# Multi-adapter LoRA gated FFN followed by a codebook-quantised low-rank weight layer

A Trainium2 kernel in raw Bass, and a series of changes to it. Each change is traced through the code, then its result is given.

The kernel handles four groups of 512 tokens in two phases: `ffn` computes a gated FFN with per-sequence adapters, and `second` multiplies its result by an effective weight built on the side. The sync queue streams weights and activations, the scalar engine rounds each tile to a high part, the vector engine forms the low part, and the tensor engine sums three products in PSUM. Between those units the vector engine runs 71 `steps` for each of seven weight pieces per group: it adds an adapter product, compares against `thr` into `q_mask` slots, and picks codes with `copy_predicated` in two chains. The bank `q_ps` holds both the product written by `delta` and the code table `code_ps`. Pool loads the inputs of each piece and stores `q_acc`; counting semaphores such as `q_step`, `q_loaded`, `delta_done` and `piece_stored`, some with starting credits, order everything.

## The inputs

The reference program's inputs, by name, type and shape:

~~~text
x: float32 [32, 64, 1024]
itok_B_2_6: int32 [32]
condB_codebook: float32 [32]
L0_cond_W_gate: float32 [2752, 1024]
L0_cond_W_up: float32 [2752, 1024]
L0_cond_W_down: float32 [1024, 2752]
L0_cond_A_gate: float32 [1, 16, 16, 1024]
L0_cond_B_gate: float32 [1, 16, 2752, 16]
L0_cond_A_up: float32 [1, 16, 16, 1024]
L0_cond_B_up: float32 [1, 16, 2752, 16]
L0_cond_A_down: float32 [1, 16, 16, 2752]
L0_cond_B_down: float32 [1, 16, 1024, 16]
L1_cond_weight: float32 [1024, 1024]
L1_cond_scale_log: float32 [1024, 8, 1]
L1_cond_lora_A: float32 [64, 1024]
L1_cond_lora_B: float32 [1024, 64]
~~~

## The kernel

This version passes the check below. Parts that the changes do not touch are left out, as marked.

~~~python
import concourse.bass as bass
from concourse import mybir
from contextlib import ExitStack
F32 = mybir.dt.float32
F32R = mybir.dt.float32r
I32 = mybir.dt.int32
U8 = mybir.dt.uint8
ALU = mybir.AluOpType
ACT = mybir.ActivationFunctionType
AX = mybir.AxisListType
P = 128
BATCH, SEQ, H = 32, 64, 1024
F = 2752
RANK, NADAPT = 16, 16
LRANK = 64
NCODE = 32
TG = 512
NG = BATCH * SEQ // TG
BG = TG // SEQ
NPAIR = BG // 2
KT = H // P
NT = F // P
FREST = F - NT * P
FT = NT + 1
FC = 3
HT = H // P
UNIT = KT * P
U_A, U_P = 0, 2
U_M = U_P + 2 * NT
U_AD = U_M + 1
U_D = U_AD + FC
U_FFN = U_D + FC * HT
SLOTS = 4
LN_B = FT + HT
PIECES = [(256 * i, 256) for i in range(5)] + [(1280, 384), (1664, 384)]
QCOLS = sum(w for _, w in PIECES)
QW = max(w for _, w in PIECES)
NQ = len(PIECES) * NG
assert QCOLS * NG == KT * H and U_FFN % SLOTS == 0
NPIECE = len(PIECES)
BUFFERS = 2
MID = NCODE // 2
QSTEPS = 5 + 2 * (NCODE - 1) + 4
HALF = float(0.5)
LOG2E = 1.4426950408889634
LN2_HI, LN2_LO = 0.693359375, -2.12194440e-4
EXP_POLY = [1.9875691500e-4, 1.3981999507e-3, 8.3334519073e-3, 4.1665795894e-2, 1.6666665459e-1,
            5.0000001201e-1]
ROUND = 12582912.0
def build(nc, x_in, idx_in, code_in, w_in, agu_in, bgu_in, ad_in, bd_in, qw_in, slog_in, qa_in, qb_in,
          mask_gu_in, mask_d_in, out):
    ctx = ExitStack()
    with ctx:
        def sb(name, shape, dt=F32):
            return ctx.enter_context(nc.sbuf_tensor(name, shape, dt))
        def sem(name):
            return ctx.enter_context(nc.semaphore(name))
        def dram(name, shape):
            return nc.dram_tensor(name, shape, F32, kind="Internal").ap()
# ... lines 60 to 81 left out
        gated = sb("gated", [P, 2, TG])
        x1 = sb("x1", [P, 2, TG])
        x_raw = sb("x_raw", [P, 2, TG])
        q_w = sb("q_w", [P, QW])
        q_scale = sb("q_scale", [P, QW])
        q_recip = sb("q_recip", [P, QW])
        q_delta = sb("q_delta", [P, QW])
        q_acc = sb("q_acc", [P, QW])
        q_acc2 = sb("q_acc2", [P, QW])
        q_mask = sb("q_mask", [P, 6, QW], U8)
        q_a = sb("q_a", [LRANK, P])
        q_b = sb("q_b", [LRANK, QW])
        code = sb("code", [P, NCODE])
        small = sb("small", [P, NCODE])
        amax = sb("amax", [P, 1])
        thr = sb("thr", [P, NCODE + 1])
        idx_raw = sb("idx_raw", [1, BATCH], I32)
        idx_f = sb("idx_f", [1, 2, BATCH])
        idx = sb("idx", [1, BATCH], I32)
        def f32(ap):
            return ap.bitcast(F32)
        def bank(name):
            return ctx.enter_context(nc.psum_tensor(name, [P, TG], F32))
        gate_ps = [bank("gate_ps0"), bank("gate_ps1")]
        up_ps = [bank("up_ps0"), bank("up_ps1")]
        t_ps = bank("t_ps")
        out_ps = [bank("out_ps0"), bank("out_ps1")]
        q_ps = bank("q_ps")
        code_ps = q_ps[:, QW:QW + NCODE]
        idx_loaded, code_loaded, masks_loaded = sem("idx_loaded"), sem("code_loaded"), sem("masks_loaded")
        slog_loaded, scale_stored = sem("slog_loaded"), sem("scale_stored")
        a_gathered, b_gathered, d_gathered = sem("a_gathered"), sem("b_gathered"), sem("d_gathered")
        w_loaded = [sem("w_loaded0"), sem("w_loaded1")]
        x_loaded = [sem("x_loaded0"), sem("x_loaded1")]
        b_loaded, q_loaded = sem("b_loaded"), sem("q_loaded")
        w_rounded, w_split = sem("w_rounded"), sem("w_split")
        x_rounded, x_split = sem("x_rounded"), sem("x_split")
        b_rounded, b_split = sem("b_rounded"), sem("b_split")
        silu_done, act_rounded = sem("silu_done"), sem("act_rounded")
        prod_done, act_split, evac_done = sem("prod_done"), sem("act_split"), sem("evac_done")
        t_masked_s, t_rounded_s, t_rest_s = sem("t_masked_s"), sem("t_rounded_s"), sem("t_rest_s")
        t_hi_placed, t_lo_placed = sem("t_hi_placed"), sem("t_lo_placed")
        xsum_done = sem("xsum_done")
        x1_stored, x1_free = sem("x1_stored"), sem("x1_free")
# ... lines 126 to 129 left out
        def loop(engine, end):
            return nc.Fori(0, end, engines=[engine.engine], hint_back_edge=True)
        block = ctx.enter_context(nc.Block())
        @block.sync
        def _(sp):
            def wait(semaphore, value):
                sp.wait_ge(semaphore, value)
                sp.nop(nofuse=True)
            def load_unit(c, half, src):
                if half is not None:
                    wait(w_split, half * 2 + (c - 1))
                sp.dma_start(w_raw[:, c % 2, :], src).then_inc(w_loaded[c % 2], 16)
            def a_gu(g, s):
                return agu_g[bass.ds(g, 1), s, :, :, :, :].rearrange("a p m b n -> (a p) (m b n)")
            def a_d(g, s):
                return ad_g[bass.ds(g, 1), s, :, :, :].rearrange("a p b n -> (a p) (b n)")
            def w_eff(o):
                return weff_d[:, :, o * P:(o + 1) * P]
            def load_x(m, j, src):
                if not isinstance(m, int) or m >= 2:
                    wait(x_split, m - 1)
                sp.dma_start(x_raw[:, j % 2, :], src[:, j, :]).then_inc(x_loaded[j % 2], 16)
            def load_b(n, src, width):
                wait(b_split, n + 1)
                for c in range(3):
                    sp.dma_start(b_raw[32 * c:32 * c + 32, :, 0:width], src).then_inc(b_loaded, 16)
            def adapter(g, b):
                return bass.ds(sp.value_load(idx[0:1, bass.ds(g * BG + b, 1)], min_val=0, max_val=NADAPT - 1), 1)
            def gather_a(g, s, b, one):
                sp.dma_start(agu_g[bass.ds(g, 1), bass.ds(s, 1), :, :, b, :].rearrange("a s p m n -> (a s p) m n"),
                             agu_in[one, :, :, :].rearrange("a p m n -> (a p) m n")).then_inc(a_gathered, 16)
            def gather_b(g, s, b, one):
                rows, pair = slice(b % 2 * RANK, b % 2 * RANK + RANK), bass.ds(s * 2 + b // 2, 1)
                sp.dma_start(bgu_g[bass.ds(g, 1), :, rows, pair, :].rearrange("a t k c n -> (a t) (k c) n"),
                             bgu_in[one, :, :, :].rearrange("a t k n -> (a t) k n")).then_inc(b_gathered, 16)
            def gather_d(g, s, b, one):
                rows, pair = slice(b % 2 * RANK, b % 2 * RANK + RANK), bass.ds(s * 2 + b // 2, 1)
                sp.dma_start(ad_g[bass.ds(g, 1), :, :, bass.ds(s * 4 + b, 1), :].rearrange("a t p b n -> (a t) p (b n)"),
                             ad_in[one, :, :, :].rearrange("a t p n -> (a t) p n")).then_inc(d_gathered, 16)
                sp.dma_start(bd_g[bass.ds(g, 1), :, rows, pair, :].rearrange("a t k c n -> (a t) (k c) n"),
                             bd_in[one, :, :, :].rearrange("a t k n -> (a t) k n")).then_inc(d_gathered, 16)
            sp.dma_start(idx_raw[:, :], idx_in).then_inc(idx_loaded, 16)
            for j in range(2):
                load_x(j, j, x_in[0, :, :, :])
            wait(idx_ready, 1)
            for b in range(BG):
                gather_a(0, b // 4, b % 4, adapter(0, b))
            for b in range(BG):
                gather_b(0, b // 4, b % 4, adapter(0, b))
            wait(a_gathered, 16 * BG)
            for s in range(2):
                load_unit(U_A + s, None, a_gu(0, s))
# ... lines 182 to 187 left out
            def b_source(g, n):
                if n < FT:
                    return bgu_g[bass.ds(g, 1), n, :, :, :].rearrange("a r c n -> (a r) c n")
                return bd_g[bass.ds(g, 1), n - FT, :, :, :].rearrange("a r c n -> (a r) c n")
            def ffn(g, last):
                half = g * (U_FFN // 2)
                def before(c):
                    if 5 <= c <= 5 + 2 * NT and c % 2 == 1:
                        q = (c - 5) // 2
                        load_b(g * LN_B + q, b_source(g, q), 2 * P)
                    if 52 <= c <= 73 and (c - 52) % 3 == 0:
                        n = FT + (c - 52) // 3
                        load_b(g * LN_B + n, b_source(g, n), P)
                    if 50 <= c <= 71 and (c - 50) % 3 == 0:
                        j = (c - 50) // 3
                        if last:
                            if j == 0:
                                wait(x1_stored, 16 * HT)
                            load_x((g + 1) * KT + j, j, x1_d[0, :, :, :])
                        else:
                            load_x((g + 1) * KT + j, j, x_in[bass.ds(g + 1, 1), :, :, :].rearrange("a p k n -> (a p) k n"))
# ... lines 209 to 222 left out
                unit(4)
                wait(b_gathered, (g + 1) * (16 * BG))
                unit(5)
                wait(d_gathered, (g + 1) * (2 * 16 * BG))
                with loop(sp, 2) as i:
                    for k in range(16):
# ... lines 229 to 241 left out
                if not last:
                    wait(a_gathered, (g + 2) * (16 * BG))
                for c in range(U_FFN, U_FFN + SLOTS):
                    if last:
                        wait_w_eff(c - U_FFN)
                    unit(c)
            def wait_w_eff(o):
                after = sum(at % H >= (o + 1) * P for at, _ in PIECES[-2:])
                wait(weff_stored, 16 * (NQ - after))
            def second(g, last):
                half = NG * (U_FFN // 2) + g * (HT // 2)
                m = (NG + 1) * KT + g * KT
                if not last:
                    wait(x1_stored, (g + 2) * (16 * HT))
                    src = x1_d[bass.ds(g + 1, 1), :, :, :].rearrange("a p k n -> (a p) k n")
                    load_x(m, 0, src)
                    load_x(m + 1, 1, src)
                for c in range(SLOTS, HT):
                    wait_w_eff(c)
                    load_unit(c, half, w_eff(c))
                if not last:
                    for c in range(SLOTS):
                        load_unit(HT + c, half, w_eff(c))
                    for j in range(2, KT):
                        load_x(m + j, j, src)
            with loop(sp, NG - 1) as g:
                ffn(g, False)
            ffn(NG - 1, True)
            with loop(sp, NG - 1) as g:
                second(g, False)
            second(NG - 1, True)
        @block.gpsimd
        def _(pool):
            def wait(semaphore, value):
                pool.wait_ge(semaphore, value)
                pool.nop(nofuse=True)
            pool.sem_inc(x1_free, BUFFERS)
            pool.sem_inc(piece_stored, 1)
            pool.dma_start(code[:, :], code_in[0:1, :].to_broadcast([P, NCODE])).then_inc(code_loaded, 16)
            pool.dma_start(q_scale[:, 0:KT * H // P], slog_in).then_inc(slog_loaded, 16)
            pool.dma_start(mask_gu[:, :], mask_gu_in).then_inc(masks_loaded, 16)
            pool.dma_start(mask_d[:, :], mask_d_in).then_inc(masks_loaded, 16)
            wait(scale_ready, 1)
            pool.dma_start(scale_d[0, :, :], q_scale[:, 0:KT * H // P]).then_inc(scale_stored, 16)
            pool.dma_start(scale_d[1, :, :], q_recip[:, 0:KT * H // P]).then_inc(scale_stored, 16)
            wait(scale_stored, 32)
            scale_row = scale_d.rearrange("a p n -> a (p n)")
            weff_flat = weff_d.rearrange("p k n -> p (k n)")
            def load_piece(g, i):
                at, width = PIECES[i]
                pos = bass.ds(g * QCOLS + at, width)
                pool.dma_start(q_a[:, :], qa_in[:, bass.ds(g * 8 + at // 256, 1), :].rearrange("r a n -> r (a n)")).then_inc(q_loaded, 16)
                pool.dma_start(q_b[:, 0:width], qb_in[:, at:at + width]).then_inc(q_loaded, 16)
                pool.dma_start(q_w[:, 0:width], qw_in[:, pos]).then_inc(q_loaded, 16)
                for r, buffer in ((1, q_recip), (0, q_scale)):
                    pool.dma_start(buffer[:, 0:width], scale_row[r:r + 1, pos].to_broadcast([P, width])).then_inc(q_loaded, 16)
            def store_x1(n, j, dst):
                wait(evac_done, n + 1 + BUFFERS)
                pool.dma_start(dst, x1[:, j % 2, :]).then_inc(x1_stored, 16)
                wait(x1_stored, n * 16 + 16)
                pool.sem_inc(x1_free, 1)
            def piece(g, last, i):
                n, (at, width) = g * NPIECE + i, PIECES[i]
                wait(q_step, n * QSTEPS + (QSTEPS + 1))
                if i + 1 < NPIECE:
                    load_piece(g, i + 1)
                elif not last:
                    load_piece(g + 1, 0)
                pool.dma_start(weff_flat[:, bass.ds(g * QCOLS + at, width)], q_acc[:, 0:width]).then_inc(weff_stored, 16)
                wait(weff_stored, n * 16 + 16)
                pool.sem_inc(piece_stored, 1)
            def ffn(g, last):
                for i in range(5):
                    piece(g, last, i)
                for j in range(HT):
                    store_x1(g * HT + j, j, x1_d[bass.ds(g, 1), :, j, :].rearrange("a p n -> (a p) n"))
                    if j % 4 == 3:
                        piece(g, last, 5 + j // 4)
            def second(g):
                for o in range(HT):
                    store_x1(NG * HT + g * HT + o, o, out[bass.ds(g, 1), o, :, :].rearrange("a p n -> (a p) n"))
# ... lines 323 to 326 left out
            with loop(pool, NG) as g:
                second(g)
            wait(x1_stored, 16 * 2 * NG * HT)
        @block.scalar
        def _(act):
            def copy(dst, src):
                return nc.scalar.activation(dst, src, ACT.Copy)
            def round_unit(c, half):
                act.wait_ge(w_loaded[c % 2], 16 * (half + (c // 2 + 1)))
                copy(w_hi[:, c % SLOTS, :], w_raw[:, c % 2, :]).then_inc(w_rounded, 1)
            def round_x(m, j, half, evac):
                act.wait_ge(x_loaded[j % 2], 16 * (half + (j // 2 + 1)))
                if evac:
                    act.wait_ge(evac_done, m - KT + 1 + BUFFERS)
                return copy(x_hi[:, j:j + 1, :] if isinstance(j, int) else x_hi[:, j, :], x_raw[:, j % 2:j % 2 + 1, :])
            def round_b(n, width):
                act.wait_ge(b_loaded, n * 48 + 48)
                copy(b_stack[:, :, 0:width], b_raw[:, :, 0:width]).then_inc(b_rounded, 1)
            def place_t(n, half_rows, dst):
                act.wait_ge(t_masked_s, n + 1)
                copy(t_rounded[:, :], t_masked[:, :]).then_inc(t_rounded_s, 1)
                act.wait_ge(t_rounded_s, n + 1)
                parts = [(c, m, p) for c in range(2) for m in range(2) for p in range(2)]
                for c, m, p in parts:
                    rows = slice(32 * (2 * m + p), 32 * (2 * m + p) + 32)
                    last = copy(dst(slice(32 * c, 32 * c + 32), m, p), f32(t_source(rows, half_rows, m, p)))
                last.then_inc(t_hi_placed, 1)
            def t_source(rows, both_sets, m, p):
                if both_sets:
                    return t_rounded[rows, :].rearrange("r (s p n) -> r s p n", s=2, p=2)[:, :, p, :]
                return t_rounded[rows, (2 * m + p) * P:(2 * m + p + 1) * P]
            def gu_dst(rows, m, p):
                return t_gu[rows, m, :, :].rearrange("r (s p) n -> r s p n", s=2)[:, :, p, :]
            def d_dst(rows, m, p):
                return t_d[rows, 2 * m + p, :]
            def silu_pair(q, k):
                act.wait_ge(act_split, q + 1)
                nc.scalar.activation(gated[:, k % 2, :], gate_ps[k % 2][:, :], ACT.Silu).then_inc(silu_done, 1)
            def round_act(q, k, dst):
                act.wait_ge(prod_done, q + 1 + BUFFERS)
                copy(dst, gated[:, k % 2:k % 2 + 1, :]).then_inc(act_rounded, 1)
# ... lines 368 to 375 left out
            def ffn(g):
                base, half = g * U_FFN, g * (U_FFN // 2)
                def done(v):
                    act.wait_ge(unit_done, base + (v + 1))
# ... lines 380 to 413 left out
                with loop(act, 2) as it:
                    for k in range(12):
                        act.wait_ge(unit_done, base + it * 12 + (U_D + 1 + k))
                        if k % 3 == 0:
                            round_b(g * LN_B + it * 4 + (FT + k // 3), P)
                        if k % 3 == 2:
                            j = it * 4 + k // 3
                            act.wait_ge(x_loaded[(k // 3) % 2], 16 * ((g + 1) * 4 + it * 2 + (k // 3 // 2 + 1)))
                            act.wait_ge(evac_done, g * HT + j + (1 + BUFFERS))
                            copy(x_hi[:, bass.ds(j, 1), :], x_raw[:, (k // 3) % 2:(k // 3) % 2 + 1, :]).then_inc(x_rounded, 1)
                        round_unit(52 + k, half + it * 6)
            def second(g, last):
                base, half = NG * U_FFN + g * HT, NG * (U_FFN // 2) + g * (HT // 2)
                m = (NG + 1) * KT + g * KT
                for v in range(HT):
                    if v == HT - 1 and not last:
                        for k in range(KT - 1):
                            act.wait_ge(x_used, g * (KT - 1) + (k + 1))
                            round_x(m + k, k, (NG + 1) * 4 + g * 4, True).then_inc(x_rounded, 1)
                    act.wait_ge(unit_done, base + (v + 1))
                    if v == HT - 1 and not last:
                        round_x(m + v, v, (NG + 1) * 4 + g * 4, True).then_inc(x_rounded, 1)
                    if v < HT - SLOTS or not last:
                        round_unit(SLOTS + v, half)
# ... lines 438 to 441 left out
            second(NG - 1, True)
        @block.vector
        def _(dve):
            def step(n, ins):
                ins.then_inc(setup_step, 1)
                dve.wait_ge(setup_step, n)
            for credited in (prod_done, act_split, evac_done):
                dve.sem_inc(credited, BUFFERS)
            dve.sem_inc(b_split, 1)
            dve.sem_inc(q_step, 1)
            dve.wait_ge(idx_loaded, 16)
            n = 0
            chain = []
            fa, fb = idx_f[:, 0, :], idx_f[:, 1, :]
            chain.append(lambda: nc.vector.tensor_copy(fa, idx_raw[:, :]))
            chain.append(lambda: nc.vector.tensor_scalar(fb, fa, 0.0, float(NADAPT), ALU.is_lt, ALU.mult))
            chain.append(lambda: nc.vector.tensor_tensor(fa, fa, fb, ALU.add))
            chain.append(lambda: nc.vector.tensor_scalar(fb, fa, 0.0, float(NADAPT - 1), ALU.max, ALU.min))
            for n, make in enumerate(chain):
                step(n + 1, make())
            nc.vector.tensor_copy(idx[:, :], fb).then_inc(idx_ready, 1)
            def split_unit(c, u):
                dve.wait_ge(w_rounded, u + 1)
                nc.vector.tensor_tensor(w_lo[:, c % SLOTS, :], w_raw[:, c % 2, :], f32(w_hi[:, c % SLOTS, :]),
                                        ALU.subtract).then_inc(w_split, 1)
            def split_x(m, j, at):
                dve.wait_ge(x_rounded, m + 1)
                nc.vector.tensor_tensor(x_lo[:, at, :], x_raw[:, j % 2:j % 2 + 1, :], f32(x_hi[:, at, :]),
                                        ALU.subtract).then_inc(x_split, 1)
            def split_b(n, width):
                rows = slice(2 * RANK, 4 * RANK)
                dve.wait_ge(b_rounded, n + 1)
                nc.vector.tensor_tensor(b_stack[rows, :, 0:width], b_raw[rows, :, 0:width],
                                        f32(b_stack[rows, :, 0:width]), ALU.subtract).then_inc(b_split, 1)
            for j in range(2):
                split_x(j, j, slice(j, j + 1))
# ... lines 478 to 503 left out
            for make in chain:
                n += 1
                step(n, make())
            nc.vector.tensor_copy(code_ps, code[:, :]).then_inc(code_ready, 1)
            dve.wait_ge(slog_loaded, 16)
            w = KT * H // P
            sx, sn, sr, sp_ = q_scale[:, 0:w], q_scale[:, w:2 * w], q_scale[:, 2 * w:3 * w], q_scale[:, 3 * w:4 * w]
            s1, s2 = q_w[:, 0:w], q_w[:, w:2 * w]
            STT = nc.vector.scalar_tensor_tensor
# ... lines 513 to 540 left out
            def piece_steps(n, width):
                delta, w, acc = q_delta[:, 0:width], q_w[:, 0:width], q_acc[:, 0:width]
                steps = []
                def add(make, after=None, before=None):
                    at = len(steps)
                    need = at if after is None else after
                    def run():
                        if before:
                            before()
                        if need > 0:
                            dve.wait_ge(q_step, n * QSTEPS + (need + 1))
                        make().then_inc(q_step, 1)
                    steps.append(run)
                def inputs():
                    dve.wait_ge(q_loaded, n * 80 + 80)
                    dve.wait_ge(delta_done, n + 1)
                add(lambda: nc.vector.tensor_scalar(delta, q_ps[:, 0:width], HALF, None, ALU.mult), before=inputs)
                add(lambda: nc.vector.tensor_tensor(w, w, delta, ALU.add))
                add(lambda: nc.vector.tensor_tensor(w, w, q_recip[:, 0:width], ALU.mult))
                add(lambda: nc.vector.tensor_copy(q_acc2[:, 0:width], code[:, MID:MID + 1].to_broadcast([P, width])),
                    after=0)
                add(lambda: nc.vector.tensor_copy(acc, code[:, 0:1].to_broadcast([P, width])), after=0,
                    before=lambda: dve.wait_ge(piece_stored, n + 1))
                chains = ((acc, 0), (q_acc2[:, 0:width], MID))
                def above(chain, i, after):
                    first = chains[chain][1]
                    add(lambda: nc.vector.tensor_scalar(q_mask[:, 2 * (i % 3) + chain, 0:width], w,
                                                        thr[:, first + i + 1:first + i + 2], None, ALU.is_gt), after=after)
                def take(chain, i, before=None):
                    target, first = chains[chain]
                    code_of = code_ps[:, first + i + 1:first + i + 2]
                    add(lambda: nc.vector.copy_predicated(target, q_mask[:, 2 * (i % 3) + chain, 0:width],
                                                          code_of.to_broadcast([P, width])), after=0, before=before)
                def settle():
                    at = len(steps)
                    def run():
                        dve.wait_ge(q_step, n * QSTEPS + (at + 1))
                        dve.nop(nofuse=True)
                    return run
                above(0, 0, len(steps))
                above(1, 0, 0)
                for i in range(MID - 1):
                    if i + 1 < MID - 1:
                        above(0, i + 1, 0)
                        above(1, i + 1, len(steps) - 1)
                        take(0, i)
                    else:
                        take(0, i, settle())
                    take(1, i)
                add(lambda: nc.vector.tensor_scalar(q_mask[:, 2 * ((MID - 1) % 3), 0:width], w,
                                                    thr[:, MID:MID + 1], None, ALU.is_gt))
                add(lambda: nc.vector.copy_predicated(acc, q_mask[:, 2 * ((MID - 1) % 3), 0:width],
                                                      q_acc2[:, 0:width]), after=0, before=settle())
                add(lambda: nc.vector.tensor_tensor(acc, acc, w, ALU.subtract))
                add(lambda: nc.vector.tensor_tensor(acc, acc, w, ALU.add))
                add(lambda: nc.vector.tensor_tensor(acc, acc, q_scale[:, 0:width], ALU.mult))
                add(lambda: nc.vector.tensor_tensor(acc, acc, delta, ALU.add))
                assert len(steps) == QSTEPS
                return steps
            def share(steps, k, of):
                for run in steps[QSTEPS * k // of:QSTEPS * (k + 1) // of]:
                    run()
            def place_t(n, mask, src, dst, pairs):
                nc.vector.tensor_tensor(t_masked[:, :].rearrange("p (a n) -> p a n", a=pairs),
                                        t_ps[:, :].rearrange("p (a n) -> p a n", a=pairs), mask,
                                        ALU.mult).then_inc(t_masked_s, 1)
                dve.wait_ge(t_rounded_s, n + 1)
                nc.vector.tensor_tensor(t_masked[:, :], t_masked[:, :], f32(t_rounded[:, :]),
# ... lines 609 to 615 left out
            LO = slice(4 * RANK, 6 * RANK)
            def place_gu(g):
                place_t(2 * g, mask_gu[:, :].rearrange("p (a n) -> p a n", a=1).to_broadcast([P, 2, TG // 2]),
                        lambda rows, m, p: t_masked[rows, :].rearrange("r (s p n) -> r s p n", s=2, p=2)[:, :, p, :],
                        lambda m, p: t_gu[LO, m, :, :].rearrange("r (s p) n -> r s p n", s=2)[:, :, p, :], 2)
            def place_d(g):
                place_t(2 * g + 1, mask_d[:, :].rearrange("p (a n) -> p a n", a=1),
                        lambda rows, m, p: t_masked[rows, (2 * m + p) * P:(2 * m + p + 1) * P],
                        lambda m, p: t_d[LO, 2 * m + p, :], 1)
            def product(q, k):
                dve.wait_ge(silu_done, q + 1)
                nc.vector.tensor_tensor(gated[:, k % 2, :], gated[:, k % 2, :], up_ps[k % 2][:, :],
                                        ALU.mult).then_inc(prod_done, 1)
            def split_act(q, k, at):
                dve.wait_ge(act_rounded, q + 1)
                nc.vector.tensor_tensor(act_lo[:, at, :], gated[:, k % 2:k % 2 + 1, :], f32(act_hi[:, at, :]),
                                        ALU.subtract).then_inc(act_split, 1)
            def residual(n, j, at):
                dve.wait_ge(x1_free, n + 1)
                nc.vector.tensor_tensor(x1[:, j % 2:j % 2 + 1, :], f32(x_hi[:, at, :]), f32(x_lo[:, at, :]),
                                        ALU.add).then_inc(xsum_done, 1)
            def evacuate(n, j):
                dve.wait_ge(xsum_done, n + 1)
                nc.vector.tensor_tensor(x1[:, j % 2, :], x1[:, j % 2, :], out_ps[j % 2][:, :],
                                        ALU.add).then_inc(evac_done, 1)
            dve.wait_ge(masks_loaded, 32)
            def ffn(g):
                base = g * U_FFN
                def done(v):
                    dve.wait_ge(unit_done, base + (v + 1))
# ... lines 646 to 651 left out
                with loop(dve, 5) as i:
                    steps = piece_steps(g * NPIECE + i, 256)
                    for k in range(8):
                        dve.wait_ge(unit_done, base + i * 8 + (3 + k))
                        if k % 2 == 1:
                            q = i * 4 + k // 2
                            product(g * FT + q, k // 2)
                            split_b(g * LN_B + q + 1, 2 * P)
                            split_act(g * FT + q, k // 2, bass.ds(q, 1))
                        split_unit(6 + k, base + i * 8 + (6 + k))
                        if k >= 2:
                            share(steps, k - 2, 6)
                done(42)
                split_unit(46, base + 46)
                done(43)
                product(g * FT + 20, 0)
                split_b(g * LN_B + 21, 2 * P)
                split_act(g * FT + 20, 0, slice(20, 21))
                split_unit(47, base + 47)
                done(44)
                dve.wait_ge(silu_done, g * FT + 22)
                nc.vector.tensor_tensor(gated[0:FREST, 1, :], gated[FREST:P, 1, :], gate_ps[1][FREST:P, :],
                                        ALU.mult).then_inc(prod_done, 1)
                dve.wait_ge(act_rounded, g * FT + 22)
                nc.vector.tensor_tensor(act_lo[0:FREST, NT, :], gated[0:FREST, 1, :],
# ... lines 677 to 684 left out
                with loop(dve, 2) as it:
                    steps = piece_steps(g * NPIECE + it + 5, PIECES[5][1])
                    for k in range(12):
                        j = it * 4 + k // 3
                        if k % 3 == 2:
                            residual(g * HT + j, k // 3, bass.ds(j, 1))
                        dve.wait_ge(unit_done, base + it * 12 + (U_D + 1 + k))
                        if k % 3 == 0:
                            split_b(g * LN_B + FT + j, P)
                        if k % 3 == 2:
                            evacuate(g * HT + j, k // 3)
                            split_x((g + 1) * KT + j, k // 3, bass.ds(j, 1))
                        split_unit(52 + k, base + it * 12 + (52 + k))
                        if k >= 3:
                            share(steps, k - 3, 9)
            def second(g, last):
                base = NG * U_FFN + g * HT
                m = (NG + 1) * KT + g * KT
                for v in range(HT):
                    n = NG * HT + g * HT + v
                    if v == HT - 1 and not last:
                        for k in range(KT - 1):
                            split_x(m + k, k, slice(k, k + 1))
                    residual(n, v, slice(v, v + 1))
                    dve.wait_ge(unit_done, base + (v + 1))
                    evacuate(n, v)
                    if v == HT - 1 and not last:
                        split_x(m + v, v, slice(v, v + 1))
                    if v < HT - SLOTS or not last:
                        split_unit(SLOTS + v, base + SLOTS + v)
# ... lines 715 to 720 left out
        def _(pe):
            mm = nc.tensor.matmul
            def three(out_ap, w_hi_ap, w_lo_ap, m_hi, m_lo, start, stop=False):
                mm(out_ap, w_hi_ap, m_hi, start=start, stop=False)
                mm(out_ap, w_hi_ap, m_lo, start=False, stop=False)
                return mm(out_ap, w_lo_ap, m_hi, start=False, stop=stop)
            def unit(slot, out_ap, moving, start=True, stop=False, tiles=KT, wait=None, mark=None):
                for k in range(tiles):
                    if wait:
                        wait(k)
                    m_hi, m_lo = moving(k)
                    n = m_hi.shape[0]
                    cols = slice(k * P, (k + 1) * P)
                    last = three(out_ap, w_hi[0:n, slot, cols], w_lo[0:n, slot, cols], m_hi, m_lo,
                                 start and k == 0, stop and k == tiles - 1)
                    if mark:
                        mark(k, last)
                return last
            def x_moving(k):
                return x_hi[:, k, :], x_lo[:, k, :]
            def lora(out_tile, b_ap, t_ap, stop=True):
                for pair in range(NPAIR):
                    last = mm(out_tile[:, pair * P:(pair + 1) * P], b_ap[:, pair, :], t_ap[:, pair, :],
                              start=False, stop=stop and pair == NPAIR - 1)
                return last
            def delta(n, width):
                pe.wait_ge(q_loaded, n * 80 + 80)
                mm(q_ps[:, 0:width], q_a[:, :], q_b[:, 0:width], start=True, stop=True).then_inc(delta_done, 1)
            def pair(base, c, q, k, n_b, first=None):
                pe.wait_ge(w_split, base + c + 1)
                pe.wait_ge(prod_done, q + 1)
                unit(c % SLOTS, gate_ps[k % 2][:, :], x_moving)
                pe.wait_ge(b_split, n_b + 2)
                if first is not None:
                    pe.wait_ge(t_hi_placed, 2 * first + 1)
                    pe.wait_ge(t_lo_placed, 2 * first + 1)
                lora(gate_ps[k % 2], b_stack[:, :, 0:P], t_gu[:, 0, :, :]).then_inc(unit_done, 1)
            def pair_up(base, c, k):
                pe.wait_ge(w_split, base + c + 1)
                unit(c % SLOTS, up_ps[k % 2][:, :], x_moving)
                lora(up_ps[k % 2], b_stack[:, :, P:2 * P], t_gu[:, 1, :, :]).then_inc(unit_done, 1)
            def ffn(g):
                base = g * U_FFN
                for s in range(2):
                    pe.wait_ge(w_split, base + s + 1)
                    cols = slice(s * TG // 2, (s + 1) * TG // 2)
                    for k in range(KT):
                        if s == 0:
                            pe.wait_ge(x_split, g * KT + (k + 1))
                        last = three(t_ps[:, cols], w_hi[:, s, k::KT], w_lo[:, s, k::KT], x_hi[:, k, cols],
                                     x_lo[:, k, cols], k == 0, k == KT - 1)
                    last.then_inc(unit_done, 1)
                with loop(pe, 5) as i:
                    for k in range(8):
                        if k == 3:
                            delta(g * NPIECE + i, 256)
                        if k % 2 == 0:
                            pair(base + i * 8, 2 + k, g * FT + i * 4 + k // 2, k // 2, g * LN_B + i * 4 + k // 2,
                                 g if k == 0 else None)
                        else:
                            pair_up(base + i * 8, 2 + k, k // 2)
                pair(base, 42, g * FT + 20, 0, g * LN_B + 20)
                pair_up(base, 43, 0)
                pe.wait_ge(w_split, base + U_M + 1)
                pe.wait_ge(prod_done, g * FT + NT + 1)
                unit(U_M % SLOTS, gate_ps[1][:, :], x_moving)
                pe.wait_ge(b_split, g * LN_B + FT + 1)
                lora(gate_ps[1], b_stack[:, :, 0:P], t_gu[:, 0, :, :], stop=False)
                lora(gate_ps[1], b_stack[:, :, P:2 * P], t_gu[:, 1, :, :]).then_inc(unit_done, 1)
                def act_moving(t):
                    rows = FREST if t == NT else P
                    return act_hi[0:rows, t, :], act_lo[0:rows, t, :]
                for s in range(FC):
                    c = U_AD + s
                    pe.wait_ge(w_split, base + c + 1)
                    for k in range(min(KT, FT - s * KT)):
                        t = s * KT + k
                        m_hi, m_lo = act_moving(t)
                        n = m_hi.shape[0]
                        pe.wait_ge(act_split, g * FT + (t + 1 + BUFFERS))
                        last = three(t_ps[:, :], w_hi[0:n, c % SLOTS, k::KT], w_lo[0:n, c % SLOTS, k::KT], m_hi, m_lo,
                                     t == 0, t == FT - 1)
                    last.then_inc(unit_done, 1)
                with loop(pe, 2) as it:
                    for k in range(12):
# ... lines 806 to 808 left out
                        n = g * HT + it * 4 + jj
                        pe.wait_ge(w_split, base + it * 12 + (c + 1))
                        if s == 0:
                            pe.wait_ge(evac_done, n + 1)
                        last = unit(c % SLOTS, out_ps[jj % 2][:, :], lambda k: act_moving(s * KT + k), start=s == 0,
                                    tiles=min(KT, FT - s * KT))
                        if s == 2:
                            if k == 2:
                                pe.wait_ge(t_hi_placed, 2 * g + 2)
                                pe.wait_ge(t_lo_placed, 2 * g + 2)
                            pe.wait_ge(b_split, g * LN_B + it * 4 + (FT + jj + 2))
                            last = lora(out_ps[jj % 2], b_stack[:, :, 0:P], t_d[:, :, :])
                        last.then_inc(unit_done, 1)
                        if k == 3:
                            delta(g * NPIECE + it + 5, PIECES[5][1])
            def second(g):
                base = NG * U_FFN + g * HT
                for o in range(HT):
                    pe.wait_ge(w_split, base + o + 1)
                    pe.wait_ge(evac_done, g * HT + (NG * HT + o + 1))
                    def wait(k):
                        pe.wait_ge(x_split, NG * KT + g * KT + (k + 1))
                    def mark(k, last):
                        if k < KT - 1:
                            last.then_inc(x_used, 1)
                    unit(o % SLOTS, out_ps[o % 2][:, :], x_moving, stop=True, wait=wait if o == 0 else None,
                         mark=mark if o == HT - 1 else None).then_inc(unit_done, 1)
            with loop(pe, NG) as g:
                ffn(g)
            with loop(pe, NG) as g:
                second(g)
def kernel(**inputs):
# ... lines 841 to 843 left out
    def tiles(w, n_k, n_m):
        return w.reshape(n_m, -1, n_k, P).transpose(0, 3, 2, 1)
    def padded(a, axis, size):
        shape = list(a.shape)
        shape[axis] = size - shape[axis]
        return np.concatenate([a, np.zeros(shape, a.dtype)], axis)
# ... lines 850 to 854 left out
    FP = FC * KT * P
# ... lines 856 to 890 left out
    aps = {n: nc.dram_tensor(n, a.shape, mybir.dt.from_np(a.dtype), kind="ExternalInput").ap()
           for n, a in arrays.items()}
    out = nc.dram_tensor("out", [NG, HT, P, TG], F32, kind="ExternalOutput").ap()
# ... lines 894 to 897 left out
~~~

## The check

Each version is built for the chip and then run in the instruction-level simulator with its race detector on. The run must end, and the outputs must be finite and agree with the reference within bounds. A version can fail by a data race (a PSUM bank conflict among them), a semaphore race, a deadlock, NaN or inf, wrong values, a read of memory that it has not written, or a refusal by the build. The simulator fills memory that was never written with NaN and refuses most reads of bytes that still belong to an earlier tile.

## Change 1, to the kernel above

~~~diff
--- before.py
+++ after.py
@@ -113,7 +113,7 @@
         a_gathered, b_gathered, d_gathered = sem("a_gathered"), sem("b_gathered"), sem("d_gathered")
         w_loaded = [sem("w_loaded0"), sem("w_loaded1")]
         x_loaded = [sem("x_loaded0"), sem("x_loaded1")]
-        b_loaded, q_loaded = sem("b_loaded"), sem("q_loaded")
+        b_loaded, q_loaded, q_ab_loaded = sem("b_loaded"), sem("q_loaded"), sem("q_ab_loaded")
         w_rounded, w_split = sem("w_rounded"), sem("w_split")
         x_rounded, x_split = sem("x_rounded"), sem("x_split")
         b_rounded, b_split = sem("b_rounded"), sem("b_split")
@@ -275,8 +275,13 @@
             def wait(semaphore, value):
                 pool.wait_ge(semaphore, value)
                 pool.nop(nofuse=True)
+            def load_adapter(g, i):
+                at, width = PIECES[i]
+                pool.dma_start(q_a[:, :], qa_in[:, bass.ds(g * 8 + at // 256, 1), :].rearrange("r a n -> r (a n)")).then_inc(q_ab_loaded, 16)
+                pool.dma_start(q_b[:, 0:width], qb_in[:, at:at + width]).then_inc(q_ab_loaded, 16)
             pool.sem_inc(x1_free, BUFFERS)
             pool.sem_inc(piece_stored, 1)
+            load_adapter(0, 0)
             pool.dma_start(code[:, :], code_in[0:1, :].to_broadcast([P, NCODE])).then_inc(code_loaded, 16)
             pool.dma_start(q_scale[:, 0:KT * H // P], slog_in).then_inc(slog_loaded, 16)
             pool.dma_start(mask_gu[:, :], mask_gu_in).then_inc(masks_loaded, 16)
@@ -290,8 +295,6 @@
             def load_piece(g, i):
                 at, width = PIECES[i]
                 pos = bass.ds(g * QCOLS + at, width)
-                pool.dma_start(q_a[:, :], qa_in[:, bass.ds(g * 8 + at // 256, 1), :].rearrange("r a n -> r (a n)")).then_inc(q_loaded, 16)
-                pool.dma_start(q_b[:, 0:width], qb_in[:, at:at + width]).then_inc(q_loaded, 16)
                 pool.dma_start(q_w[:, 0:width], qw_in[:, pos]).then_inc(q_loaded, 16)
                 for r, buffer in ((1, q_recip), (0, q_scale)):
                     pool.dma_start(buffer[:, 0:width], scale_row[r:r + 1, pos].to_broadcast([P, width])).then_inc(q_loaded, 16)
@@ -302,11 +305,13 @@
                 pool.sem_inc(x1_free, 1)
             def piece(g, last, i):
                 n, (at, width) = g * NPIECE + i, PIECES[i]
-                wait(q_step, n * QSTEPS + (QSTEPS + 1))
-                if i + 1 < NPIECE:
-                    load_piece(g, i + 1)
-                elif not last:
-                    load_piece(g + 1, 0)
+                more, after = i + 1 < NPIECE or not last, (g, i + 1) if i + 1 < NPIECE else (g + 1, 0)
+                if more:
+                    wait(delta_done, n + 1)
+                    load_adapter(*after)
+                wait(q_step, n * QSTEPS + 2 * QSTEPS)
+                if more:
+                    load_piece(*after)
                 pool.dma_start(weff_flat[:, bass.ds(g * QCOLS + at, width)], q_acc[:, 0:width]).then_inc(weff_stored, 16)
                 wait(weff_stored, n * 16 + 16)
                 pool.sem_inc(piece_stored, 1)
@@ -448,7 +453,7 @@
             for credited in (prod_done, act_split, evac_done):
                 dve.sem_inc(credited, BUFFERS)
             dve.sem_inc(b_split, 1)
-            dve.sem_inc(q_step, 1)
+            dve.sem_inc(q_step, QSTEPS)
             dve.wait_ge(idx_loaded, 16)
             n = 0
             chain = []
@@ -548,11 +553,11 @@
                         if before:
                             before()
                         if need > 0:
-                            dve.wait_ge(q_step, n * QSTEPS + (need + 1))
+                            dve.wait_ge(q_step, n * QSTEPS + (need + QSTEPS))
                         make().then_inc(q_step, 1)
                     steps.append(run)
                 def inputs():
-                    dve.wait_ge(q_loaded, n * 80 + 80)
+                    dve.wait_ge(q_loaded, n * 48 + 48)
                     dve.wait_ge(delta_done, n + 1)
                 add(lambda: nc.vector.tensor_scalar(delta, q_ps[:, 0:width], HALF, None, ALU.mult), before=inputs)
                 add(lambda: nc.vector.tensor_tensor(w, w, delta, ALU.add))
@@ -574,7 +579,7 @@
                 def settle():
                     at = len(steps)
                     def run():
-                        dve.wait_ge(q_step, n * QSTEPS + (at + 1))
+                        dve.wait_ge(q_step, n * QSTEPS + (at + QSTEPS))
                         dve.nop(nofuse=True)
                     return run
                 above(0, 0, len(steps))
@@ -659,8 +664,7 @@
                             split_b(g * LN_B + q + 1, 2 * P)
                             split_act(g * FT + q, k // 2, bass.ds(q, 1))
                         split_unit(6 + k, base + i * 8 + (6 + k))
-                        if k >= 2:
-                            share(steps, k - 2, 6)
+                        share(steps, k, 8)
                 done(42)
                 split_unit(46, base + 46)
                 done(43)
@@ -695,8 +699,7 @@
                             evacuate(g * HT + j, k // 3)
                             split_x((g + 1) * KT + j, k // 3, bass.ds(j, 1))
                         split_unit(52 + k, base + it * 12 + (52 + k))
-                        if k >= 3:
-                            share(steps, k - 3, 9)
+                        share(steps, k, 12)
             def second(g, last):
                 base = NG * U_FFN + g * HT
                 m = (NG + 1) * KT + g * KT
@@ -744,7 +747,8 @@
                               start=False, stop=stop and pair == NPAIR - 1)
                 return last
             def delta(n, width):
-                pe.wait_ge(q_loaded, n * 80 + 80)
+                pe.wait_ge(q_ab_loaded, n * 32 + 32)
+                pe.wait_ge(q_step, n * QSTEPS + 1)
                 mm(q_ps[:, 0:width], q_a[:, :], q_b[:, 0:width], start=True, stop=True).then_inc(delta_done, 1)
             def pair(base, c, q, k, n_b, first=None):
                 pe.wait_ge(w_split, base + c + 1)
@@ -772,7 +776,7 @@
                     last.then_inc(unit_done, 1)
                 with loop(pe, 5) as i:
                     for k in range(8):
-                        if k == 3:
+                        if k == 1:
                             delta(g * NPIECE + i, 256)
                         if k % 2 == 0:
                             pair(base + i * 8, 2 + k, g * FT + i * 4 + k // 2, k // 2, g * LN_B + i * 4 + k // 2,
@@ -819,7 +823,7 @@
                             pe.wait_ge(b_split, g * LN_B + it * 4 + (FT + jj + 2))
                             last = lora(out_ps[jj % 2], b_stack[:, :, 0:P], t_d[:, :, :])
                         last.then_inc(unit_done, 1)
-                        if k == 3:
+                        if k == 1:
                             delta(g * NPIECE + it + 5, PIECES[5][1])
             def second(g):
                 base = NG * U_FFN + g * HT
~~~

The change loads `q_a` and `q_b` earlier under `q_ab_loaded`, issues `delta` at `k == 1`, raises the `q_step` credit to `QSTEPS`, and spreads the steps over every `k`. Two things are to be checked: whether every wait on `delta_done` can be met without a cycle, and whether `delta`'s write to the `q_ps` bank is ordered against the preceding piece's reads of `code_ps`.

In the first loops the vector engine's step 0 waits on `delta_done` at `k == 0`, where its `unit_done` wait counts no further than that `pair`. `delta` stands ahead of the `k == 1` `pair_up` and asks for `q_ab_loaded`, which Pool feeds after the preceding `delta_done`, and for an earlier piece's step. On the first trip of the second loops it follows unit 49, split before unit 52. No circle closes.

`q_ps` holds `delta`'s columns and, from column 384, `code_ps`, in one bank. `delta` waits `q_step` at `n * QSTEPS + 1`; with the credit of 71, piece 1 needs only step 0 of piece 0. The preceding `pair` waits `b_split` at 6, credit 1, hence the split made at vector `k == 7`. That split precedes `share(steps, 7, 8)`, steps 62 to 70.

Steps 62, 63 and 64 are `take(1, 13)`, `take(0, 14)` and `take(1, 14)`, all reading `code_ps`. Nothing orders the tensor write after them. The Trainium skill, page "PSUM — Partial Sum Buffer", makes two engines on one bank and quadrant a collision even at disjoint columns.

Verdict: it fails with a data race.

Result: the version failed with a data race.

~~~text
PsumBankConflict: PSUM bank conflict (core 0): PE WRITE(q_ps) and the earlier DVE READ(q_ps) both use PSUM bank 7, partitions 0-31, and nothing orders them: the earlier instruction is DVE instruction #156 and engine PE is only synchronized with DVE instructions through #153. Two engines may not access one 2048-byte PSUM bank within the same 32-partition quadrant at the same time, reads included and whether or not their bytes overlap (here partitions 0-127 on DVE and 0-127 on PE): the bank is one single-ported RAM per partition and the hardware does not arbitrate. On trn2 the NEFF runs to completion and NRT reports TRAINIUM_NC_ERROR_TYPE_PSUM_COLLISION (NRT_EXEC_COMPLETED_WITH_ERR, code 1004), a colliding read can return corrupted data and a colliding Activation or DVE write is mostly dropped; measured for every pairing of a PE write, an Activation read or write and a DVE read or write in one block, clean across quadrants and across banks. Order the two with a semaphore wait, or put them on different banks. (neuron-cc's scheduler fences such pairs, in a pass concourse does not run; Tile serializes the accesses to each PSUM bank.)
[cut]
~~~

## Change 2, to the kernel above

~~~diff
--- before.py
+++ after.py
@@ -659,8 +659,8 @@
                             split_b(g * LN_B + q + 1, 2 * P)
                             split_act(g * FT + q, k // 2, bass.ds(q, 1))
                         split_unit(6 + k, base + i * 8 + (6 + k))
-                        if k >= 2:
-                            share(steps, k - 2, 6)
+                        if k >= 1:
+                            share(steps, k - 1, 7)
                 done(42)
                 split_unit(46, base + 46)
                 done(43)
@@ -695,8 +695,8 @@
                             evacuate(g * HT + j, k // 3)
                             split_x((g + 1) * KT + j, k // 3, bass.ds(j, 1))
                         split_unit(52 + k, base + it * 12 + (52 + k))
-                        if k >= 3:
-                            share(steps, k - 3, 9)
+                        if k >= 2:
+                            share(steps, k - 2, 10)
             def second(g, last):
                 base = NG * U_FFN + g * HT
                 m = (NG + 1) * KT + g * KT
@@ -772,7 +772,7 @@
                     last.then_inc(unit_done, 1)
                 with loop(pe, 5) as i:
                     for k in range(8):
-                        if k == 3:
+                        if k == 2:
                             delta(g * NPIECE + i, 256)
                         if k % 2 == 0:
                             pair(base + i * 8, 2 + k, g * FT + i * 4 + k // 2, k // 2, g * LN_B + i * 4 + k // 2,
~~~

The change starts the piece steps one `k` earlier in both vector loops, over 7 and 10 shares, and issues `delta` at `k == 2` in the first tensor loop only. Two things are to be checked: whether the tensor engine can reach `delta` after its `k == 3` unit while the vector engine waits on `delta_done` at `k == 2`, and whether the first loop's `delta_done` wait can likewise be met.

In the second loops the vector engine, at `k == 2` of the first trip, has seen 51 units done and split unit 54 before step 0 waits on `delta_done`. The tensor engine then has unit 51 left before `delta`. Unit 51 precedes 54 in the vector engine's own splitting order. Opening output `it * 4 + 1`, it needs `evac_done` at `g * HT + it * 4 + 2`; less the credit of 2, those evacuations belong to earlier trips. `delta` also needs `q_loaded`, which Pool feeds once the preceding piece's 71 steps are counted and, on the second trip, after it has stored outputs evacuated in the first. It is reached.

In the first loops step 0 runs at `k == 1`, after `unit_done` has counted that `pair_up`. `delta` stands ahead of the `k == 2` `pair`, so only `q_loaded` lies between, and the wait is met.

Seven shares and ten shares each cover all 71 steps. The waits inside `steps` are unchanged: from i = 2 on, step 7+4i rewrites a slot read at step 1+4i, and the wait at step 4+4i covers through 2+4i wherever shares break. Pool's load after all 71 steps also keeps `delta`'s write behind every `code_ps` read.

Verdict: it passes the check.

Result: the version passed the check.

## Change 3, to the kernel above

~~~diff
--- before.py
+++ after.py
@@ -88,7 +88,7 @@
         q_delta = sb("q_delta", [P, QW])
         q_acc = sb("q_acc", [P, QW])
         q_acc2 = sb("q_acc2", [P, QW])
-        q_mask = sb("q_mask", [P, 6, QW], U8)
+        q_mask = sb("q_mask", [P, 4, QW], U8)
         q_a = sb("q_a", [LRANK, P])
         q_b = sb("q_b", [LRANK, QW])
         code = sb("code", [P, NCODE])
@@ -564,12 +564,12 @@
                 chains = ((acc, 0), (q_acc2[:, 0:width], MID))
                 def above(chain, i, after):
                     first = chains[chain][1]
-                    add(lambda: nc.vector.tensor_scalar(q_mask[:, 2 * (i % 3) + chain, 0:width], w,
+                    add(lambda: nc.vector.tensor_scalar(q_mask[:, 2 * (i % 2) + chain, 0:width], w,
                                                         thr[:, first + i + 1:first + i + 2], None, ALU.is_gt), after=after)
                 def take(chain, i, before=None):
                     target, first = chains[chain]
                     code_of = code_ps[:, first + i + 1:first + i + 2]
-                    add(lambda: nc.vector.copy_predicated(target, q_mask[:, 2 * (i % 3) + chain, 0:width],
+                    add(lambda: nc.vector.copy_predicated(target, q_mask[:, 2 * (i % 2) + chain, 0:width],
                                                           code_of.to_broadcast([P, width])), after=0, before=before)
                 def settle():
                     at = len(steps)
@@ -587,9 +587,9 @@
                     else:
                         take(0, i, settle())
                     take(1, i)
-                add(lambda: nc.vector.tensor_scalar(q_mask[:, 2 * ((MID - 1) % 3), 0:width], w,
+                add(lambda: nc.vector.tensor_scalar(q_mask[:, 2 * ((MID - 1) % 2), 0:width], w,
                                                     thr[:, MID:MID + 1], None, ALU.is_gt))
-                add(lambda: nc.vector.copy_predicated(acc, q_mask[:, 2 * ((MID - 1) % 3), 0:width],
+                add(lambda: nc.vector.copy_predicated(acc, q_mask[:, 2 * ((MID - 1) % 2), 0:width],
                                                       q_acc2[:, 0:width]), after=0, before=settle())
                 add(lambda: nc.vector.tensor_tensor(acc, acc, w, ALU.subtract))
                 add(lambda: nc.vector.tensor_tensor(acc, acc, w, ALU.add))
~~~

The change shrinks `q_mask` from six slots to four and indexes it modulo 2 instead of 3 in `above`, `take` and the final mask steps. Two things are to be checked: whether each `above` that reuses a `q_mask` slot is ordered after the `take` that last read it, and whether the final comparison's slot is free of pending reads when it is written.

Number the entries of `steps` from 0: `above(0, i + 1)` is step 7+4i, `above(1, i + 1)` step 8+4i, `take(0, i)` step 9+4i. Of these only the `above(1, ...)` entry waits, through step 6+4i. With two slots per chain, `above(0, 3)`, step 15, writes slot `2 * (3 % 2)` = 2, which `take(0, 1)`, step 13, reads. The wait in force is that of step 12, which covers steps 0 through 10.

In the first loops, slot 0's reuse at step 11 is spared by a share boundary, where `split_act` waits on `act_rounded`. There steps 11 to 22 form one share, so no wait separates 13 from 15. Chain 1 is covered, since step 8+4i waits through the `take` at 6+4i. The write of slot 2 at step 15 is unordered against its reader.

The final comparison, step 65, writes slot `2 * ((MID - 1) % 2)` = 2, last read by `take(0, 13)` at step 61. Its default wait covers steps 0 through 64, so that slot is free. The mask of each `i` does match; what breaks is the ordering at step 15, a data race on `q_mask`.

Verdict: it fails with a data race.

Result: the version failed with a data race.

~~~text
RaceCondition: Single-core race (core 0)
WRITE(q_mask) without proper synchronization with prior op READ(q_mask) which is DVE instruction #97, but this WRITE is only synchronized with DVE instructions through #91.
Prior Instruction I-3901 : DVE CopyPredicated out=[dt.float32@q_acc_set:[[384, 128], [1, 256]]] in=[dt.uint8@q_mask_set+768:[[1536, 128], [1, 256]], dt.float32@q_ps_set+386:[[512, 128], [0, 256]]]  update:S[q_step]++1
Current Instruction I-3903 : DVE TensorScalarPtr out=[dt.uint8@q_mask_set+768:[[1536, 128], [1, 256]]] in=[dt.float32@q_w_set:[[384, 128], [1, 256]], dt.float32@thr_set+4:[[33, 128], [1, 1]]] op0=AluOpType.is_gt reverse0=False op1=AluOpType.bypass reverse1=False apply_transpose=False is_tensor_scalar_addr=False is_scalar_tensor_tensor=False is_tensor_tensor_scan=False negate_second_output=False  update:S[q_step]++1
~~~
